# A change to a kernel

A Trainium2 kernel in Tile for eight cores. Each change is traced through the code before it is run; then its result is given, and at the end why.

## The inputs

From the reference program:

~~~python
kernel_name = 'mk_decoder_preln_d1_seqx_r4_de38f0'
~~~

The reference program's inputs, by name, type and shape, before any split over the cores:

~~~text
x: bfloat16 [2, 1024, 256]
ctx_768: bfloat16 [2, 64, 192]
L0_attn_Wq: bfloat16 [256, 256]
L0_attn_Wk: bfloat16 [256, 256]
L0_attn_Wv: bfloat16 [256, 256]
L0_attn_Wo: bfloat16 [256, 256]
L0_attn_W_down_kv: bfloat16 [256, 64]
L0_attn_W_up_k: bfloat16 [64, 256]
L0_attn_W_up_v: bfloat16 [64, 256]
L0_xattn_q_w: bfloat16 [256, 256]
L0_xattn_q_b: bfloat16 [256]
L0_xattn_kv_w: bfloat16 [192, 512]
L0_xattn_kv_b: bfloat16 [512]
L0_xattn_proj_w: bfloat16 [256, 256]
L0_xattn_proj_b: bfloat16 [256]
L0_ffn_Wr: bfloat16 [256, 16]
L0_ffn_Wg: bfloat16 [16, 256, 128]
L0_ffn_Wu: bfloat16 [16, 256, 128]
L0_ffn_Wd: bfloat16 [16, 128, 256]
L0_ffn_Sg: bfloat16 [256, 256]
L0_ffn_Su: bfloat16 [256, 256]
L0_ffn_Sd: bfloat16 [256, 256]
~~~

## The kernel

This version passes the check below.

~~~python
import ml_dtypes
import numpy as np
import concourse.bass as bass
from concourse import mybir
from concourse.libnrt import PhysicalAddress, get_dma_mask_from_physical, logical_to_physical_core_id
ACT = mybir.ActivationFunctionType
ALU = mybir.AluOpType
AX = mybir.AxisListType
F32 = mybir.dt.float32
BF = mybir.dt.bfloat16
F16 = mybir.dt.float16
U32 = mybir.dt.uint32
RATE = 0.01 * 0.01
SHIFT = 30.0
EPS = 1e-5
def input_shard_spec():
    return {"x": ("core_a", None, None), "ctx_768": ("core_a", None, None)}
def _tables():
    j = np.arange(1024, dtype=np.float64)
    f = np.zeros((4, 128, 1160), np.float64)
    for r in range(4):
        up = (j + 256 * r < 1024).astype(np.float64)
        up[:256] = 1.0
        plus = up * np.exp(-RATE * j)
        minus = (1 - up) * np.exp(RATE * (j - 1024))
        cols = np.r_[0:256, 392:1160]
        f[r, :64, cols] = plus[:, None]
        f[r, 64:, cols] = minus[:, None]
        f[r, 64:, 256:384] = np.exp(RATE * j[:128])
        f[r, :, 384:392] = (1.0 / (plus + minus)).reshape(8, 128).T
    i = np.arange(256, dtype=np.float64)
    sg = np.exp(RATE * np.stack([i, -i])) / 16.0
    g = np.repeat(sg, 64, axis=0)
    k = np.arange(128)
    small = np.zeros((128, 154))
    small[:, 0:128] = np.minimum(1.0, np.exp(2 * RATE * (k[:, None] - k[None, :])))
    small[k, 128 + k // 16] = 1
    small[k, 136 + k // 64] = 1
    small[:, 138:154] = np.arange(16)
    sel = np.zeros((128, 8, 2, 64))
    for h in range(16):
        sel[h, h // 2, h % 2, :] = -1
    f32 = lambda a, *s: np.ascontiguousarray(a.reshape(*s), dtype=np.float32)
    return (
        f32(f, 512, 1160),
        f32(g, 128, 256),
        f32(small, 128, 154),
        np.ascontiguousarray(sel.reshape(128, 1024)).astype(ml_dtypes.bfloat16),
        np.eye(128, dtype=np.float16),
        np.eye(128).astype(ml_dtypes.bfloat16),
    )
def kernel(tc, ins, outs):
    nc = tc.nc
    out = outs[0]
    V, S, G, T, SP = nc.vector, nc.scalar, nc.gpsimd, nc.tensor, nc.sync
    ftab, gtab, stab, selt, idt, idbt = [
        nc.inline_tensor(a, name=f"tab{n}") for n, a in enumerate(_tables())
    ]
    from contextlib import ExitStack
    with ExitStack() as es:
        cp = es.enter_context(tc.tile_pool(name="const", bufs=1))
        wp = es.enter_context(tc.tile_pool(name="work", bufs=2))
        fp = es.enter_context(tc.tile_pool(name="ffn", bufs=3))
        pp_ = es.enter_context(tc.tile_pool(name="probs", bufs=10))
        ps_o = es.enter_context(tc.tile_pool(name="ps_o", bufs=1, space=bass.MemoryType.PSUM))
        ps_m = es.enter_context(tc.tile_pool(name="ps_m", bufs=2, space=bass.MemoryType.PSUM))
        es_s = es.enter_context(ExitStack())
        ps_s = es_s.enter_context(tc.tile_pool(name="ps_s", bufs=2, space=bass.MemoryType.PSUM))
        def ctile(shape, dt, name):
            return cp.tile(shape, dt, name=name, tag=name)
        def mps(shape, dt=F32):
            return ps_m.tile(shape, dt, name="mps", tag="mps")
        x = ins["x"]
        pid = SP.partition_id()
        r4 = SP.snap(pid % 4)
        xr = [ctile([128, 2, 256], BF, f"xr{p}") for p in range(4)]
        def load_x(p):
            SP.dma_start(
                out=xr[p][:],
                in_=x[0, bass.ds(((r4 + p) % 4) * 256, 256), :].rearrange("(t p) d -> p t d", p=128),
            )
        def load(eng, shape, src, name, dt=BF):
            t = ctile(shape, dt, name)
            eng.dma_start(out=t[:], in_=src)
            return t
        wupk = ctile([128, 256], BF, "wupk")
        wupv = ctile([128, 256], BF, "wupv")
        fac = ctile([128, 1160], F32, "fac")
        mhalf = ctile([128, 2], F32, "mhalf")
        V.memset(mhalf[:], -0.5)
        ident = load(S, [128, 128], idt[:, :], "ident", F16)
        wk = load(S, [128, 2, 256], ins["L0_attn_Wk"].rearrange("(p j) n -> p j n", j=2), "wk")
        wv = load(S, [128, 2, 256], ins["L0_attn_Wv"].rearrange("(p j) n -> p j n", j=2), "wv")
        load_x(0)
        wd_ = load(G, [128, 2, 64], ins["L0_attn_W_down_kv"].rearrange("(m p) c -> p m c", p=128), "wdn")
        gt = load(G, [128, 256], gtab[:, :], "gt", F32)
        S.dma_start(out=wupk[0:64, :], in_=ins["L0_attn_W_up_k"][:, :])
        wq = load(SP, [128, 2, 256], ins["L0_attn_Wq"].rearrange("(p j) n -> p j n", j=2), "wq")
        small = load(S, [128, 154], stab[:, :], "small", F32)
        wact = ctile([128, 2], F32, "wact")
        S.activation(out=wact[:], in_=mhalf[:], func=ACT.Exp)
        mt, mk, mv_, iota = small[:, 0:128], small[:, 128:136], small[:, 136:138], small[:, 138:154]
        load_x(1)
        load_x(2)
        SP.dma_start(out=fac[:, 0:392], in_=ftab[bass.ds(r4 * 128, 128), 0:392])
        load_x(3)
        SP.dma_start(out=fac[:, 392:1160], in_=ftab[bass.ds(r4 * 128, 128), 392:1160])
        SP.dma_start(out=wupv[0:64, :], in_=ins["L0_attn_W_up_v"][:, :])
        SP.dma_start(out=wupv[64:128, :], in_=ins["L0_attn_W_up_v"][:, :])
        identb = load(SP, [128, 128], idbt[:, :], "identb", BF)
        ctx = load(SP, [64, 192], ins["ctx_768"][0], "ctx")
        kvw = ctile([128, 2, 512], BF, "kvw")
        SP.dma_start(out=kvw[:, 0, :], in_=ins["L0_xattn_kv_w"][0:128, :])
        SP.dma_start(out=kvw[0:64, 1, :], in_=ins["L0_xattn_kv_w"][128:192, :])
        brow = ctile([128, 4, 256], BF, "brow")
        wo = load(SP, [128, 2, 256], ins["L0_attn_Wo"].rearrange("(c p) n -> p c n", p=128), "wo")
        qw = load(SP, [128, 2, 256], ins["L0_xattn_q_w"].rearrange("(p j) n -> p j n", j=2), "qw")
        pw = load(SP, [128, 2, 256], ins["L0_xattn_proj_w"].rearrange("(c p) n -> p c n", p=128), "pw")
        sel = load(SP, [128, 8, 128], selt.rearrange("p (a b) -> p a b", a=8), "sel", BF)
        wr = load(SP, [128, 2, 16], ins["L0_ffn_Wr"].rearrange("(p j) e -> p j e", j=2), "wr")
        sgw = load(SP, [128, 2, 256], ins["L0_ffn_Sg"].rearrange("(p j) n -> p j n", j=2), "sgw")
        suw = load(SP, [128, 2, 256], ins["L0_ffn_Su"].rearrange("(p j) n -> p j n", j=2), "suw")
        sdw = load(SP, [128, 2, 256], ins["L0_ffn_Sd"].rearrange("(c p) n -> p c n", p=128), "sdw")
        wg, wu, wd = [], [], []
        for q in range(4):
            es4 = slice(4 * q, 4 * q + 4)
            wg.append(load(SP, [128, 4, 2, 128], ins["L0_ffn_Wg"][es4].rearrange("e (p j) n -> p e j n", j=2), f"wg{q}"))
            wu.append(load(SP, [128, 4, 2, 128], ins["L0_ffn_Wu"][es4].rearrange("e (p j) n -> p e j n", j=2), f"wu{q}"))
            wd.append(load(SP, [128, 4, 256], ins["L0_ffn_Wd"][es4].rearrange("e f n -> f e n"), f"wd{q}"))
        PEN = mybir.EngineType
        warm = ctile([128, 2], F32, "warm")
        V.memset(warm[:], 1.0)
        G.tensor_tensor(out=warm[:], in0=warm[:], in1=mhalf[:], op=ALU.pow)
        V.memset(wupk[64:128, :], 0.0)
        zer = ctile([128, 512], F16, "zer")
        V.memset(zer[:], 0.0)
        vaug = ctile([128, 8, 16, 17], F16, "vaug")
        V.memset(vaug[:, :, :, 16:17], 1.0)
        def ln_stats(srcs, name):
            n = len(srcs)
            fin = ln_front(srcs, name)
            return fin()
        def ln_front(srcs, name):
            n = len(srcs)
            st = wp.tile([128, n, 6], F32, name="st" + name, tag="st" + name)
            mv = wp.tile([128, n, 2], F32, name="mvv" + name, tag="mvv" + name)
            ve = wp.tile([128, n], F32, name="ve" + name, tag="ve" + name)
            rs = wp.tile([128, n], F32, name="rs" + name, tag="rs" + name)
            for i in range(n):
                V.bn_stats(out=st[:, i], in_=srcs[i])
            for i in range(n):
                V.bn_aggr(out=mv[:, i], in_=st[:, i])
            V.tensor_scalar(out=ve[:], in0=mv[:, :, 1], scalar1=EPS, scalar2=None, op0=ALU.add)
            def fin():
                G.tensor_tensor(out=rs[:], in0=ve[:], in1=mhalf[:, 0:n], op=ALU.pow)
                return [(mv[:, i, 0:1], rs[:, i : i + 1]) for i in range(n)]
            return fin
        def ln_apply(src, mean, rs, name, eng=V):
            xh = wp.tile([128, 256], F16, name="xh" + name, tag="xh" + name)
            eng.tensor_scalar(out=xh[:], in0=src, scalar1=mean, scalar2=rs, op0=ALU.subtract, op1=ALU.mult)
            return xh
        def ln_nb(mean, rs, name):
            nb = wp.tile([128, 1], F32, name="nb" + name, tag="nb" + name)
            V.tensor_scalar(out=nb[:], in0=mean, scalar1=rs, scalar2=-1.0, op0=ALU.mult, op1=ALU.mult)
            return nb
        def ln_apply_act(src, rs, nb, name):
            xh = wp.tile([128, 256], F16, name="xh" + name, tag="xh" + name)
            S.activation(out=xh[:], in_=src, func=ACT.Identity, bias=nb[:], scale=rs)
            return xh
        def ln_T(tp, xh):
            for j in range(2):
                T.transpose(tp[:, j, :], xh[:].rearrange("p (d j) -> p j d", j=2)[:, j, :], ident[:])
        def layernorm_T(src):
            ((mean, rs),) = ln_stats([src], "c")
            xh = ln_apply(src, mean, rs, "c")
            yield
            tp = mps([128, 2, 128], F16)
            ln_T(tp, xh)
            return tp
        xT = [ctile([128, 2, 256], F16, f"xT{p}") for p in range(4)]
        lat = [ctile([128, 256], F16, f"lat{p}") for p in range(4)]
        latb = ctile([128, 128], F16, "latb")
        qT = [ctile([128, 2, 128], F16, f"qT{t}") for t in range(2)]
        qa = [ctile([128, 16, 128], F16, f"qa{t}") for t in range(2)]
        bd = ctile([128, 2, 8, 2, 64], F16, "bd")
        wkvT = ctile([128, 2, 2, 128], F16, "wkvT")
        wkd = ctile([128, 2, 2, 64], F16, "wkd")
        def q_proj(t):
            qp = mps([128, 2, 128])
            for c in range(2):
                for j in range(2):
                    T.matmul(qp[:, c, :], wq[:, j, c * 128 : (c + 1) * 128], xT[0][:, j, t * 128 : (t + 1) * 128], start=(j == 0), stop=(j == 1))
            (V.tensor_copy if t else S.copy)(out=qT[t][:], in_=qp[:])
        def q_absorb(t, g):
            if t == 0 and g < 2:
                qp = ps_o.tile([128, 4, 128], F32, name=f"qp{g}", tag=f"o{g}")
            else:
                qp = mps([128, 4, 128])
            c = g // 2
            for hh in range(4):
                T.matmul(qp[:, hh, :], bd[:, c, 4 * (g % 2) + hh].rearrange("p a c -> p (a c)"), qT[t][:, c, :])
            V.tensor_tensor(out=qa[t][:, 4 * g : 4 * g + 4, :], in0=qp[:], in1=gt[:, t * 128 : (t + 1) * 128].unsqueeze(1).to_broadcast([128, 4, 128]), op=ALU.mult)
        def fcol(p):
            return 0 if p == 0 else 392 + (p - 1) * 256
        def lat_mm(p, cols, dup=False):
            lo, hi = cols
            lp = mps([128, hi - lo])
            for j in range(2):
                T.matmul(lp[:], wkd[:, j].rearrange("p a c -> p (a c)"), xT[p][:, j, lo:hi], start=(j == 0), stop=(j == 1))
            V.tensor_tensor(out=lat[p][:, lo:hi], in0=lp[:], in1=fac[:, fcol(p) + lo : fcol(p) + hi], op=ALU.mult)
            if dup:
                V.tensor_tensor(out=latb[:], in0=lp[:], in1=fac[:, 256:384], op=ALU.mult)
        def v_up(p):
            vp = mps([128, 2, 256])
            for t in range(2):
                T.matmul(vp[:, t, :], lat[p][:, t * 128 : t * 128 + 128], wupv[:])
            V.tensor_tensor(out=vaug[:, 2 * p : 2 * p + 2, :, 0:16], in0=vp[:].rearrange("p t (h d) -> p t h d", d=16), in1=fac[:, 384 + 2 * p : 386 + 2 * p].unsqueeze(2).unsqueeze(3).to_broadcast([128, 2, 16, 16]), op=ALU.mult)
        def dummy(n, rhs=None):
            rhs = zer[:] if rhs is None else rhs
            wt = ps_o.tile([128, 512], F32, name="wt", tag="o1")
            for _ in range(n):
                T.matmul(wt[:, 0 : rhs.shape[-1]], zer[:, 0:128], rhs)
        def prologue():
            dummy(5)
            tp = ps_s.tile([128, 2, 512], F32, name="s", tag="s")[:, 0].rearrange("p (m j d) -> p m j d", m=2, j=2)
            for m in range(2):
                for j in range(2):
                    T.matmul(tp[:, m, j, :], wk[:, j, m * 128 : (m + 1) * 128], ident[:], start=True, stop=False)
                    T.matmul(tp[:, m, j, :], wv[:, j, m * 128 : (m + 1) * 128], ident[:], start=False, stop=True)
            S.copy(out=wkvT[:], in_=tp)
            upT = mps([128, 2, 64])
            for c in range(2):
                T.matmul(upT[:, c, :], wupk[:, c * 128 : (c + 1) * 128], ident[:, 0:64])
            def mkbd(c):
                V.tensor_tensor(out=bd[:, c, :, 0, :], in0=upT[:, c, :].unsqueeze(1).to_broadcast([128, 8, 64]), in1=mk.unsqueeze(2).to_broadcast([128, 8, 64]), op=ALU.mult)
            def dupbd(c):
                V.tensor_copy(out=bd[:, c, :, 1, :], in_=bd[:, c, :, 0, :])
            dummy(1)
            wps = ps_s.tile([128, 2, 512], F32, name="s", tag="s")[:, 0, 0:128].rearrange("p (j c) -> p j c", j=2)
            for j in range(2):
                for m in range(2):
                    T.matmul(wps[:, j, :], wkvT[:, m, j, :], wd_[:, m, :], start=(m == 0), stop=(m == 1))
            S.copy(out=wkd[:], in_=wps.unsqueeze(2).to_broadcast([128, 2, 2, 64]))
            (s0,) = ln_stats([xr[0][:, 0, :]], "a0")
            (s1,) = ln_stats([xr[0][:, 1, :]], "a1")
            mkbd(0)
            xh0 = ln_apply(xr[0][:, 0, :], *s0, "a0")
            tp0 = mps([128, 2, 128], F16)
            ln_T(tp0, xh0)
            S.copy(out=xT[0][:, :, 0:128], in_=tp0[:])
            xh1 = ln_apply(xr[0][:, 1, :], *s1, "a1")
            tp1 = mps([128, 2, 128], F16)
            ln_T(tp1, xh1)
            dummy(2, xh1[:])
            dupbd(0)
            fin1 = ln_front([xr[1][:, 0, :], xr[1][:, 1, :]], "b1")
            b0, b1 = fin1()
            V.tensor_copy(out=xT[0][:, :, 128:256], in_=tp1[:])
            q_proj(0)
            mkbd(1)
            nbs = [ln_nb(*b, f"b1{i}") for i, b in enumerate((b0, b1))]
            xb = [ln_apply_act(xr[1][:, i, :], b[1], nbs[i], f"b1{i}") for i, b in enumerate((b0, b1))]
            q_absorb(0, 0)
            lat_mm(0, (128, 256))
            q_absorb(0, 1)
            tr(1, xb)
            dupbd(1)
        sts, xhs = {}, {}
        def st(p):
            sts[p] = ln_stats([xr[p][:, 0, :], xr[p][:, 1, :]], f"b{p}")
        def xh(p):
            xhs[p] = [ln_apply(xr[p][:, i, :], *sts[p][i], f"b{p}{i}", G if p == 3 else V) for i in range(2)]
        def tr(p, xhs):
            tp = mps([128, 2, 256], F16)
            for i in range(2):
                ln_T(tp[:, :, i * 128 : (i + 1) * 128], xhs[i])
            V.tensor_copy(out=xT[p][:], in_=tp[:])
        o_ps = {}
        def open_o(t):
            o = ps_o.tile([128, 16, 17], F32, name=f"o{t}", tag=f"o{t}")
            T.matmul(o[:].rearrange("p h d -> p (h d)"), zer[:, 0:128], zer[:, 0:272], start=True, stop=False, skip_group_check=True)
            o_ps[t] = o
        sd = [ctile([128, 16, 128], F32, f"sd{t}") for t in range(2)]
        def keys(t, kt):
            return latb[:] if (t == 1 and kt == 0) else lat[kt // 2][:, (kt % 2) * 128 : (kt % 2) * 128 + 128]
        def diag(t, g):
            ds = mps([128, 4, 128]) if t == 0 else ps_o.tile([128, 4, 128], F32, name="ds", tag="o0")
            T.matmul(ds[:].rearrange("p h q -> p (h q)"), keys(t, t), qa[t][:, 4 * g : 4 * g + 4, :].rearrange("p h q -> p (h q)"))
            V.tensor_tensor(out=sd[t][:, 4 * g : 4 * g + 4, :], in0=ds[:], in1=mt.unsqueeze(1).to_broadcast([128, 4, 128]), op=ALU.mult)
        def attn_p(t, kt, half):
            if kt == t:
                src = sd[t][:, 8 * half : 8 * half + 8, :].rearrange("p h q -> p (h q)")
            else:
                s = ps_s.tile([128, 2, 512], F32, name="s", tag="s")
                for gi in range(2):
                    g = 2 * half + gi
                    T.matmul(s[:, gi, :], keys(t, kt), qa[t][:, 4 * g : 4 * g + 4, :].rearrange("p h q -> p (h q)"))
                src = s[:].rearrange("p a n -> p (a n)")
            pr = pp_.tile([128, 8, 128], BF, name="pr", tag="pr")
            S.activation(out=pr[:].rearrange("p h q -> p (h q)"), in_=src, func=ACT.Exp, bias=-SHIFT)
            return pr
        def attn_o(t, kt, half, pr, last):
            for hh in range(8):
                h = half * 8 + hh
                T.matmul(o_ps[t][:, h, :], pr[:, hh, :], vaug[:, kt, h, :], start=False, stop=last, skip_group_check=True)
        def attn(t, kt, last):
            for half in range(2):
                attn_o(t, kt, half, attn_p(t, kt, half), last)
        def normalise(o, t, name):
            rl = wp.tile([128, 16], F32, name="rl", tag="rl")
            V.reciprocal(out=rl[:], in_=o[:, :, 16])
            on = wp.tile([128, 256], F16, name="on", tag="on")
            V.tensor_tensor(out=on[:].rearrange("p (h d) -> p h d", d=16), in0=o[:, :, 0:16], in1=rl[:].unsqueeze(2).to_broadcast([128, 16, 16]), op=ALU.mult)
            yield
            tp = mps([128, 2, 128], F16)
            for c in range(2):
                T.transpose(tp[:, c, :], on[:, c * 128 : (c + 1) * 128], ident[:])
            oT = wp.tile([128, 2, 128], F16, name="oT", tag="oT")
            V.tensor_copy(out=oT[:], in_=tp[:])
            yield
            return oT
        kbd = ctile([128, 2, 512], F16, "kbd")
        vbd = ctile([128, 8, 34], F16, "vbd")
        brow_ld = [(0, ins["L0_xattn_q_b"][:].unsqueeze(0)), (1, ins["L0_xattn_kv_b"][0:256].unsqueeze(0)), (2, ins["L0_xattn_kv_b"][256:512].unsqueeze(0)), (3, ins["L0_xattn_proj_b"][:].unsqueeze(0))]
        mpad = [ctile([128, 128], BF, f"mpad{t}") for t in range(2)]
        ones = ctile([128, 128], F16, "ones")
        cT = ctile([128, 2, 2, 64], BF, "cT")
        def more_consts():
            G.memset(kvw[64:128, 1, :], 0.0)
            G.memset(brow[:], 0.0)
            for i, src in brow_ld:
                SP.dma_start(out=brow[0:1, i, :], in_=src)
            G.memset(ones[:], 1.0)
            G.memset(cT[:], 0.0)
            for t in range(2):
                G.memset(mpad[t][:], 0.0)
        def cross_prep():
            ctp = mps([128, 2, 64], BF)
            T.transpose(ctp[:, 0, :], ctx[:, 0:128], identb[0:64, 0:64])
            T.transpose(ctp[0:64, 1, :], ctx[:, 128:192], identb[0:64, 0:64])
            V.tensor_copy(out=cT[:, 0, :, :], in_=ctp[:, 0, :].unsqueeze(1).to_broadcast([128, 2, 64]))
            V.tensor_copy(out=cT[0:64, 1, :, :], in_=ctp[0:64, 1, :].unsqueeze(1).to_broadcast([64, 2, 64]))
            yield
            for gg in range(2):
                kp = mps([128, 64])
                for c in range(2):
                    T.matmul(kp[:], kvw[:, c, gg * 128 : (gg + 1) * 128], cT[:, c, 0, :], start=(c == 0), stop=False)
                T.matmul(kp[:], brow[:, 1, gg * 128 : (gg + 1) * 128], ones[:, 0:64], start=False, stop=True)
                V.tensor_tensor(out=kbd[:, gg].rearrange("p (h k) -> p h k", k=64), in0=kp[:].unsqueeze(1).to_broadcast([128, 8, 64]), in1=mk.unsqueeze(2).to_broadcast([128, 8, 64]), op=ALU.mult)
            yield
            vp = mps([128, 256])
            for c in range(2):
                T.matmul(vp[:], cT[:, c].rearrange("p a k -> p (a k)"), kvw[:, c, 256:512], start=(c == 0), stop=False)
            T.matmul(vp[:], ones[:], brow[:, 2, :], start=False, stop=True)
            v5 = vbd[:].rearrange("p a (b d) -> p a b d", d=17)
            for b in range(2):
                V.tensor_scalar(out=v5[:, :, b, 0:16], in0=vp[:].rearrange("p (a b d) -> p a b d", b=2, d=16)[:, :, b, :], scalar1=mv_[:, b : b + 1], scalar2=None, op0=ALU.mult)
                V.tensor_copy(out=v5[:, :, b, 16:17], in_=mv_[:, b : b + 1].unsqueeze(1).to_broadcast([128, 8, 1]))
        x2 = [ctile([128, 256], F32, f"x2_{t}") for t in range(2)]
        xT3 = [ctile([128, 2, 128], F16, f"xT3_{t}") for t in range(2)]
        cw = [ctile([128, 16], F16, f"cw{t}") for t in range(2)]
        def chain(t):
            oT = yield from normalise(o_ps[t], t, "a")
            ap = mps([128, 256])
            for c in range(2):
                T.matmul(ap[:], oT[:, c, :], wo[:, c, :], start=(c == 0), stop=(c == 1))
            x1 = wp.tile([128, 256], F32, name="x1", tag="x1")
            V.tensor_tensor(out=x1[:], in0=ap[:], in1=xr[0][:, t, :], op=ALU.add)
            tp = yield from layernorm_T(x1[:])
            x2T = wp.tile([128, 2, 128], F16, name="x2T", tag="x2T")
            V.tensor_copy(out=x2T[:], in_=tp[:])
            yield
            qp = mps([128, 2, 128])
            for gg in range(2):
                for j in range(2):
                    T.matmul(qp[:, gg, :], qw[:, j, gg * 128 : (gg + 1) * 128], x2T[:, j, :], start=(j == 0), stop=False)
                T.matmul(qp[:, gg, :], brow[:, 0, gg * 128 : (gg + 1) * 128], ones[:], start=False, stop=True)
            q2 = wp.tile([128, 2, 128], F16, name="q2", tag="q2")
            V.tensor_scalar(out=q2[:], in0=qp[:], scalar1=0.25, scalar2=None, op0=ALU.mult)
            yield
            for gg in range(2):
                sn = mps([128, 8, 64])
                T.matmul(sn[:].rearrange("p h k -> p (h k)"), q2[:, gg, :], kbd[:, gg, :])
                V.tensor_reduce(out=mpad[t][:, gg * 8 : gg * 8 + 8], in_=sn[:], axis=AX.X, op=ALU.max)
            yield
            mtp = mps([128, 128], BF)
            T.transpose(mtp[:], mpad[t][:], identb[:])
            mT = wp.tile([128, 128], BF, name="mT", tag="mT")
            V.tensor_copy(out=mT[:], in_=mtp[:])
            yield
            p2 = wp.tile([128, 8, 128], BF, name="p2", tag="p2")
            for gg in range(2):
                st = mps([128, 4, 128])
                for a in range(4):
                    T.matmul(st[:, a, :], kbd[:, gg, a * 128 : (a + 1) * 128], q2[:, gg, :], start=True, stop=False)
                    T.matmul(st[:, a, :], sel[:, gg * 4 + a, :], mT[:], start=False, stop=True)
                S.activation(out=p2[:, gg * 4 : gg * 4 + 4, :], in_=st[:], func=ACT.Exp)
                yield
            o2 = mps([128, 16, 17])
            for a in range(8):
                T.matmul(o2[:, 2 * a : 2 * a + 2, :].rearrange("p h d -> p (h d)"), p2[:, a, :], vbd[:, a, :])
            oT2 = yield from normalise(o2, t, "b")
            pp = mps([128, 256])
            for c in range(2):
                T.matmul(pp[:], oT2[:, c, :], pw[:, c, :], start=(c == 0), stop=False)
            T.matmul(pp[:], ones[:], brow[:, 3, :], start=False, stop=True)
            V.tensor_tensor(out=x2[t][:], in0=pp[:], in1=x1[:], op=ALU.add)
            yield
            tp = yield from layernorm_T(x2[t][:])
            V.tensor_copy(out=xT3[t][:], in_=tp[:])
            yield
            rp = mps([128, 16])
            for j in range(2):
                T.matmul(rp[:], xT3[t][:, j, :], wr[:, j, :], start=(j == 0), stop=(j == 1))
            lg = wp.tile([128, 16], F32, name="lg", tag="lg")
            V.tensor_copy(out=lg[:], in_=rp[:])
            m8 = wp.tile([128, 8], F32, name="m8", tag="m8")
            V.max(out=m8[:], in_=lg[:])
            i8 = wp.tile([128, 8], U32, name="i8", tag="i8")
            V.max_index(out=i8[:], in_max=m8[:], in_values=lg[:])
            i8f = wp.tile([128, 2], F32, name="i8f", tag="i8f")
            V.tensor_copy(out=i8f[:], in_=i8[:, 0:2])
            nm = wp.tile([128, 1], F32, name="nm", tag="nm")
            V.tensor_scalar(out=nm[:], in0=m8[:, 0:1], scalar1=-1.0, scalar2=None, op0=ALU.mult)
            ex = wp.tile([128, 16], F32, name="ex", tag="ex")
            sm = wp.tile([128, 1], F32, name="sm", tag="sm")
            S.activation(out=ex[:], in_=lg[:], func=ACT.Exp, bias=nm[:], accum_out=sm[:])
            rsm = wp.tile([128, 1], F32, name="rsm", tag="rsm")
            V.reciprocal(out=rsm[:], in_=sm[:])
            s0 = wp.tile([128, 16], F32, name="s0", tag="s0")
            V.tensor_scalar(out=s0[:], in0=iota, scalar1=i8f[:, 0:1], scalar2=None, op0=ALU.is_equal)
            s1 = wp.tile([128, 16], F32, name="s1", tag="s1")
            V.scalar_tensor_tensor(out=s1[:], in0=iota, scalar=i8f[:, 1:2], in1=s0[:], op0=ALU.is_equal, op1=ALU.add)
            V.scalar_tensor_tensor(out=cw[t][:], in0=ex[:], scalar=rsm[:], in1=s1[:], op0=ALU.mult, op1=ALU.mult)
            yield
        ot = [ctile([128, 256], BF, f"ot{t}") for t in range(2)]
        cbs = [ctile([128, 16, 128], F16, f"cbs{t}") for t in range(2)]
        def cbcast(t, ps_g):
            for grp in range(4):
                cb = ps_g.tile([128, 4, 128], F32, name="gu", tag="gu")
                for e in range(4):
                    T.matmul(cb[:, e, :], cw[t][:, grp * 4 + e : grp * 4 + e + 1].to_broadcast([128, 128]), ident[:])
                (V.tensor_copy if t and grp % 2 else S.copy)(out=cbs[t][:, 4 * grp : 4 * grp + 4, :], in_=cb[:])
                yield
        def ffn(t, ps_g):
            y = ps_o.tile([128, 256], F32, name=f"y{t}", tag=f"o{t}")
            units = [(grp * 4, 4) for grp in range(4)] + [(None, 2)]
            pend = []
            nu = 0
            def down():
                nonlocal nu
                e0, n, h2 = pend.pop(0)
                for e in range(n):
                    rhs = sdw[:, e, :] if e0 is None else wd[e0 // 4][:, e, :]
                    T.matmul(y[:], h2[:, e, :], rhs, start=(nu == 0), stop=(nu == 17))
                    nu += 1
            for e0, n in units:
                def proj(wa, sa):
                    dst = ps_g.tile([128, n, 128], F32, name="gu", tag="gu")
                    for e in range(n):
                        for j in range(2):
                            lhs = sa[:, j, e * 128 : (e + 1) * 128] if e0 is None else wa[e0 // 4][:, e, j, :]
                            T.matmul(dst[:, e, :], lhs, xT3[t][:, j, :], start=(j == 0), stop=(j == 1))
                    return dst
                def ft(name, dt=BF):
                    return fp.tile([128, n, 128], dt, name=f"{name}{t}", tag=f"{name}{t}")
                gp = proj(wg, sgw)
                th, h1, us, h2 = ft("th", F16), ft("h1"), ft("us"), ft("h2")
                S.activation(out=th[:], in_=gp[:], func=ACT.Tanh, scale=0.5)
                V.scalar_tensor_tensor(out=h1[:], in0=th[:], scalar=1.0, in1=gp[:], op0=ALU.add, op1=ALU.mult)
                yield
                up = proj(wu, suw)
                S.activation(out=us[:], in_=up[:], func=ACT.Copy, scale=0.5)
                if e0 is not None:
                    uc = ft("uc")
                    if t:
                        V.tensor_tensor(out=uc[:], in0=us[:], in1=cbs[t][:, e0 : e0 + n, :], op=ALU.mult)
                    else:
                        for i in (0, 2):
                            G.tensor_tensor(out=uc[:, i : i + 2], in0=us[:, i : i + 2], in1=cbs[t][:, e0 + i : e0 + i + 2, :], op=ALU.mult)
                    us = uc
                V.tensor_tensor(out=h2[:], in0=h1[:], in1=us[:], op=ALU.mult)
                yield
                pend.append((e0, n, h2))
                if len(pend) > 2:
                    down()
                    yield
            while pend:
                down()
            V.tensor_tensor(out=ot[t][:], in0=y[:], in1=x2[t][:], op=ALU.add)
        every = [ctile([128, 8, 256], BF, f"every{t}") for t in range(2)]
        ov = out.rearrange("b (r t p) d -> p t (b r) d", t=2, p=128)
        def send(cc, t):
            S.dma_start(out=ov[:, t, 0, :], in_=ot[t][:])
            recv = cc.sems[t]
            for arm in tc.SwitchCoreId([mybir.EngineType.Pool, mybir.EngineType.SP], n=512):
                me = arm.logical % 8
                if me == 0:
                    cc.wait_entry_barrier(synchronizes=[every[t][:]])
                    inc = 0
                    for r in range(1, 8):
                        ph = logical_to_physical_core_id(arm.logical + r, arm.node_id_4, trn_type="TRN2")
                        inc += bin(get_dma_mask_from_physical(ph, int(arm) % 128)).count("1")
                    cc.wait_inc(recv, inc, acquire=[every[t][:]])
                    SP.dma_start(out=ov[:, t, 1:8, :], in_=every[t][:, 1:8, :])
                else:
                    ph = logical_to_physical_core_id(arm.logical - me, arm.node_id_4, trn_type="TRN2")
                    pa = PhysicalAddress.from_phys(ph, node_id=arm.node_id_4)
                    cc.remote_dma(
                        every[t][:, me, :], ot[t][:], remote_sem=recv, pid=pa.pnc, routing_id=pa.rid,
                        dma_engine_mask=get_dma_mask_from_physical(int(arm) % 128, ph),
                    )
        with tc.collective(replica_groups=[list(range(8))], shared_outs=[e[:] for e in every], sems=2) as cc:
            def run(*gens):
                gens = list(gens)
                while gens:
                    for g in list(gens):
                        if next(g, g) is g:
                            gens.remove(g)
            a_steps = [(1, 0), (2, 0), (3, 0), (1, 1), (2, 1), (3, 1), (4, 0), (5, 0), (4, 1), (5, 1), (6, 0), (0, 0), (7, 0), (6, 1), (0, 1), (7, 1)]
            b_steps = [(0, 0), (2, 0), (3, 0), (4, 0), (5, 0), (6, 0), (0, 1), (2, 1), (3, 1), (4, 1), (5, 1), (6, 1), (7, 0), (7, 1), (1, 0), (1, 1)]
            L = lambda f, *a, **k: (lambda: f(*a, **k))
            hooks = {
                0: [L(lat_mm, 1, (0, 256)), L(q_absorb, 0, 2), L(st, 2)],
                1: [L(open_o, 0), L(q_absorb, 0, 3), L(st, 3), L(xh, 2)],
                2: [lambda: tr(2, xhs[2]), L(lat_mm, 0, (0, 128), dup=True), L(xh, 3)],
                3: [L(lat_mm, 2, (0, 256)), L(v_up, 0)],
                4: [L(v_up, 1), L(q_proj, 1), more_consts],
                5: [L(q_absorb, 1, 0), L(v_up, 2)],
                6: [lambda: tr(3, xhs[3]), L(q_absorb, 1, 1), L(open_o, 1)],
                7: [L(lat_mm, 3, (0, 256)), L(diag, 0, 0)],
                8: [L(v_up, 3), L(diag, 0, 1)],
                9: [L(diag, 0, 2)],
                10: [L(diag, 0, 3)],
                11: [L(q_absorb, 1, 2)],
                12: [L(q_absorb, 1, 3)],
            }
            pend = []
            left = {0: 16, 1: 16}
            def flush():
                t, kt, h, pr = pend.pop(0)
                left[t] -= 1
                attn_o(t, kt, h, pr, left[t] < 2)
            with tc.manual_schedule(engines={PEN.DVE, PEN.Activation, PEN.Pool}):
                prologue()
                for i, (kt, h) in enumerate(a_steps):
                    pend.append((0, kt, h, attn_p(0, kt, h)))
                    for f in hooks.get(i, []):
                        f()
                    if len(pend) > 4:
                        flush()
                while pend:
                    flush()
            run(cross_prep())
            run(chain(0))
            for i, (kt, h) in enumerate(b_steps):
                pend.append((1, kt, h, attn_p(1, kt, h)))
                if 9 <= i < 13:
                    diag(1, i - 9)
                if len(pend) > 2:
                    flush()
            while pend:
                flush()
            es_s.close()
            ps_g = es.enter_context(tc.tile_pool(name="ps_g", bufs=4, space=bass.MemoryType.PSUM))
            run(chain(1))
            run(cbcast(0, ps_g))
            run(ffn(0, ps_g))
            run(cbcast(1, ps_g))
            run(ffn(1, ps_g))
            send(cc, 0)
            send(cc, 1)
~~~

## The check

Each version is built for the chip and then run in the instruction-level simulator with its race detector on. The run must end, and the outputs must be finite and agree with the reference within bounds. A version can fail by a data race, a semaphore race, a deadlock, NaN or inf, wrong values, a read of memory that it has not written, or a refusal by the build. The simulator fills memory that was never written with NaN and refuses most reads of bytes that still belong to an earlier tile. Tile gives a tile its slot at its first write; tiles of one tag take their slots in the order in which the code first writes them, while other ready work may be reordered; a deadlock over slots is found when the kernel is built.

## Change 1, to the kernel above

~~~diff
--- before.py
+++ after.py
@@ -217,7 +217,7 @@
             V.tensor_tensor(out=vaug[:, 2 * p : 2 * p + 2, :, 0:16], in0=vp[:].rearrange("p t (h d) -> p t h d", d=16), in1=fac[:, 384 + 2 * p : 386 + 2 * p].unsqueeze(2).unsqueeze(3).to_broadcast([128, 2, 16, 16]), op=ALU.mult)
         def dummy(n, rhs=None):
             rhs = zer[:] if rhs is None else rhs
-            wt = ps_o.tile([128, 512], F32, name="wt", tag="o1")
+            wt = ps_o.tile([128, 512], F32, name="wt", tag="o1") if rhs is zer or not keep else mps([128, 512])
             for _ in range(n):
                 T.matmul(wt[:, 0 : rhs.shape[-1]], zer[:, 0:128], rhs)
         def prologue():
@@ -400,6 +400,8 @@
             for a in range(8):
                 T.matmul(o2[:, 2 * a : 2 * a + 2, :].rearrange("p h d -> p (h d)"), p2[:, a, :], vbd[:, a, :])
             oT2 = yield from normalise(o2, t, "b")
+            if t:
+                keep.append(oT2)
             pp = mps([128, 256])
             for c in range(2):
                 T.matmul(pp[:], oT2[:, c, :], pw[:, c, :], start=(c == 0), stop=False)
@@ -409,6 +411,8 @@
             tp = yield from layernorm_T(x2[t][:])
             V.tensor_copy(out=xT3[t][:], in_=tp[:])
             yield
+        keep = []
+        def router(t):
             rp = mps([128, 16])
             for j in range(2):
                 T.matmul(rp[:], xT3[t][:, j, :], wr[:, j, :], start=(j == 0), stop=(j == 1))
@@ -432,12 +436,11 @@
             s1 = wp.tile([128, 16], F32, name="s1", tag="s1")
             V.scalar_tensor_tensor(out=s1[:], in0=iota, scalar=i8f[:, 1:2], in1=s0[:], op0=ALU.is_equal, op1=ALU.add)
             V.scalar_tensor_tensor(out=cw[t][:], in0=ex[:], scalar=rsm[:], in1=s1[:], op0=ALU.mult, op1=ALU.mult)
-            yield
         ot = [ctile([128, 256], BF, f"ot{t}") for t in range(2)]
         cbs = [ctile([128, 16, 128], F16, f"cbs{t}") for t in range(2)]
         def cbcast(t, ps_g):
             for grp in range(4):
-                cb = ps_g.tile([128, 4, 128], F32, name="gu", tag="gu")
+                cb = mps([128, 4, 128]) if t else ps_g.tile([128, 4, 128], F32, name="gu", tag="gu")
                 for e in range(4):
                     T.matmul(cb[:, e, :], cw[t][:, grp * 4 + e : grp * 4 + e + 1].to_broadcast([128, 128]), ident[:])
                 (V.tensor_copy if t and grp % 2 else S.copy)(out=cbs[t][:, 4 * grp : 4 * grp + 4, :], in_=cb[:])
@@ -564,9 +567,14 @@
             es_s.close()
             ps_g = es.enter_context(tc.tile_pool(name="ps_g", bufs=4, space=bass.MemoryType.PSUM))
             run(chain(1))
+            router(0)
             run(cbcast(0, ps_g))
             run(ffn(0, ps_g))
+            dummy(5, keep[0][:].rearrange("p c q -> p (c q)"))
+            router(1)
+            f1 = ffn(1, ps_g)
+            next(f1)
             run(cbcast(1, ps_g))
-            run(ffn(1, ps_g))
+            run(f1)
             send(cc, 0)
             send(cc, 1)
~~~

### Trace

1. The hunks in order.
 - `dummy`: `wt` keeps tag `o1` when `rhs is zer or not keep`, else it takes an `mps` tile of shape [128,512] F32.
 - `chain`: for t=1 the `oT2` tile is appended to `keep`.
 - The tail of `chain` becomes `def router(t)`, with `keep = []` before it.
 - The last `yield` of that tail is removed.
 - `cbcast`: `cb` takes `mps` for t=1 and `gu` for t=0.
 - The end: `router(0)` runs after `chain(1)`. Then come `cbcast(0)`, `ffn(0)`, `dummy(5, keep[0]...)`, `router(1)`, one `next(f1)`, `cbcast(1)`, and the rest of `f1`.

2. Name `keep`. `dummy` and `chain` close over a variable of `kernel`. Is it bound before the first call of `dummy`? The first call is inside `prologue()`, which runs in the `with tc.manual_schedule` block near the end. `keep = []` executes earlier, as the body passes between the definitions of `chain` and `router`. It is bound and empty there.

3. Which branch does `dummy` take? `rhs` has been replaced by `zer[:]` or by the argument, so `rhs is zer` compares a view with the tile and is most likely False. `not keep` then decides. In `prologue` the calls `dummy(5)`, `dummy(1)` and `dummy(2, xh1[:])` see an empty list, so the tag is `o1` as before. `chain(0)` has t=0 and appends nothing; `chain(1)` appends once and calls no `dummy`. The final call sees one element and takes `mps`. The odd first comparison therefore changes nothing.

4. The operand of the new warm-up. `keep[0][:]` is [128,2,128] F16, rearranged to [128,256]. `wt[:, 0:256]` is 1024 bytes of a 2048-byte bank, under the 512-column limit. `zer[:, 0:128]` is F16 and set by `V.memset(zer[:], 0.0)`. Both matmul operands are in SBUF with one dtype, and the output is fp32 PSUM.

5. Is `keep[0]` still its own tile when read? Tag `oT` in `wp` has bufs=2. First writes run: chain(0) "a", chain(0) "b", chain(1) "a", chain(1) "b", occupying slots by turns. The kept one is the fourth and last, and no later code asks for tag `oT`. `wp` stays open to the end of the `ExitStack`. Its bytes are fully written by `V.tensor_copy(out=oT[:], in_=tp[:])`, on which the matmul depends through the tile. The read meets no later tenant.

6. Could the unread `wt` hold an `mps` slot for ever? Its only accessors are the five matmuls. The slot is released after them, and those matmuls wait on `oT2` and on a free slot. The next `mps` tile is `rp` of `router(1)`. Its first matmul has `start=True`, which clears the bits of that bank as the Trainium skill's PSUM page describes for `first_mm`, so stale products from `wt` cannot be added into `rp`. The five writes of `wt` come from one engine, and the page says matmuls complete in program order.

7. `router` as a plain function. The moved body held one `yield`, the last line, which the diff removes. No other `yield` remains between `rp = mps([128, 16])` and the write of `cw[t]`. If one had remained, `router(0)` would only create a generator and leave `cw` unwritten; here the body executes. Names used: `xT3`, `wr`, `wp`, `iota`, `cw`, `mps`, all of the outer function; `rp`, `lg`, `m8`, `i8`, `ex`, `sm`, `s0`, `s1` are made inside. Nothing local to `chain`, such as `x1` or `oT2`, is used.

8. Data for the routers. `xT3[0]` and `xT3[1]` are const-pool tiles with distinct names, written in full at `V.tensor_copy(out=xT3[t][:], in_=tp[:])` in each chain. Both chains finish in code before `router(0)`. `cw[0]` is written before `cbcast(0)`, and `cw[1]` before `cbcast(1)`. The `wp` tags of the router are asked for twice in total with bufs=2. `chain` remains a generator, since it still has many yields, so `run(chain(0))` works.

9. The split generator `f1`. The first `next(f1)` runs up to the first `yield` of unit 0: `gp = proj(wg, sgw)`, tanh into `th`, then `h1`. It reads `wg`, `xT3[1]` and PSUM, not `cbs[1]`. `us` and `h2` are named there but first written later. `run(cbcast(1, ps_g))` makes four trips: grp 0 writes columns 0:4 of `cbs[1]` by S, grp 1 writes 4:8 by V, grp 2 by S, grp 3 writes 12:16 by V. Only then does `run(f1)` resume with `up`, `us` and the multiply by `cbs[t][:, e0 : e0 + n, :]`. For e0=0, 4, 8, 12 every group is already written in code order. `run` calls `next(g, g)` on an already started generator without restarting it, and it drains five units and the three remaining `down` steps, so `nu` ends at 18 with `stop` at 17.

10. Slots and banks. PSUM at the end: `o0` and `o1` one bank each, `mps` two, `gu` four, eight in all, as `ps_s` is closed. `cb` is 4*128*4=2048 bytes, one bank, equal to other `mps` tiles. Order of `mps` after the chains: rp(0), wt, rp(1), cb0, cb1, cb2, cb3. rp(0) frees at `lg`; wt at its fifth matmul; rp(1) at `lg`; cb0 at its S.copy; cb2 then takes a slot. No release waits on a later member. `gp` of f1 frees at `h1`, which waits on neither `cw[1]` nor an `mps` slot. Could the tensor queue close a cycle? The proj matmuls precede the cb matmuls, and the cb matmuls wait for router results on V and S, which need only rp. No cycle appears.

11. Bank sharing and `y`. `y` for t=1 takes `o1` after `o_ps[1]`, whose last readers are in `normalise`; the new `wt` no longer uses `o1` there. ScalarE and VectorE reading alternate `cb` tiles work on different `mps` slots, hence different banks. Engines are legal: S and V read PSUM, and GpSimd gets no new PSUM operand.

12. Weighing. The riskiest new access is the late read of `keep[0]`; it is closed by the absence of any fifth `oT` tile after chain(1) "b". The next riskiest is `cbs[1]`, closed by `run(cbcast(1, ps_g))` standing before `run(f1)`. The values are the same arithmetic in a new order. The forecast is a pass.

Verdict before the run: it passes the check (chance of passing: 91 in 100).

### Result

The version passed the check.

## Why change 1 passed

A near version read memory that it had not written, or went out of bounds:

~~~text
concourse.bass_interp.WorkerFailure: Worker process crashed during simulation: 1 (exit code 1), 2 (exit code 1), 3 (exit code 1), 4 (exit code 1), 5 (exit code 1), 6 (exit code 1), 7 (exit code 1), 8 (exit code 1)
Worker 1 raised RuntimeError: Attempt to read data for sbuf tensor cbs1_240 (id: 82) accessed memory that's uninitialized
(The other workers' errors are in this exception's `raised`, and on stderr.)
~~~

From that version to this one:

~~~diff
--- before.py
+++ after.py
@@ -575,5 +575,4 @@
             f1 = ffn(1, ps_g)
             next(f1)
-            next(f1)
             run(cbcast(1, ps_g))
             run(f1)
~~~

The place most easily broken is the split of `ffn(1, ps_g)` around `run(cbcast(1, ps_g))`. The generator's first `yield` stands after `V.scalar_tensor_tensor(out=h1[:], ...)`, so the single `next(f1)` issues only `gp`, `th` and `h1`, which read `wg`, `xT3[1]` and PSUM. The read of `cbs[1]`, in `V.tensor_tensor(out=uc[:], in0=us[:], in1=cbs[t][:, e0 : e0 + n, :], op=ALU.mult)`, lies between the first and the second `yield`. Here it is issued in `run(f1)`, after the four copies of `cbcast` have written all sixteen columns of `cbs[1]` in code order, so Tile makes it wait for the copy that writes the columns it reads.

The near version has one more `next(f1)` before `run(cbcast(1, ps_g))`. That call runs unit 0 through the multiply, so `cbs[1][:, 0:4, :]` is read before any instruction in code order writes it. Tile tracks dependencies through the accesses already traced and has no earlier write to wait for. The message names exactly that tensor: `cbs1_240` "accessed memory that's uninitialized". The deciding rule comes from the code order, and the message confirms it.

`keep[0]` holds as well: it is the fourth and last tile of tag `oT`, with `bufs=2`.

On a chip. No chip run of this version is shown, and a pass in the simulator leaves that open.

The trace in hindsight. Step 9 decided it: one `next(f1)` stops before `cbs[1]` is read, and `run(cbcast(1, ps_g))` precedes `run(f1)`. Its four groups, five units and `nu` ending at 18 hold, but "the three remaining `down` steps" is false: three of the five `down` calls run inside the loop, after units 2, 3 and 4, and two remain for `while pend`. The total of 18 matmuls is unaffected.

Step 12 ranks "the late read of `keep[0]`" above the `cbs[1]` order. That is a weighing which no run here tests; the near version shows only that one more `next(f1)` breaks the `cbs[1]` order. Steps 5 and 10 recount correctly: four `oT` tiles, and 2+2+4 = 8 banks. The pass settles the slot doubt of step 10 for the build and simulator.

To carry over. When a generator is advanced by hand before the code that fills a buffer, list which instructions lie before each `yield` and count the `next` calls, because a read traced ahead of its writer gets no dependency on it.
